# A change to a kernel

A Trainium2 kernel in raw Bass for eight cores. Each change is traced through the code before it is run; then its result is given, and at the end why.

## The inputs

From the reference program:

~~~python
kernel_name = 'mk_adj_resnorm_d2_adj_r2_c2de1d'
~~~

The reference program's inputs, by name, type and shape, before any split over the cores:

~~~text
x: float32 [128, 64, 512]
adj: float32 [64, 64]
L0_gnn_W_lang: float32 [512, 512]
L0_gnn_W_grav: float32 [512, 512]
L0_gnn_W_V: float32 [512, 512]
L0_gnn_W_O: float32 [512, 512]
L0_gnn_gate_logit: float32 []
L0_gnn_log_sigma: float32 []
L1_gnn_bias: float32 [512]
~~~

## The kernel

This version passes the check below. Parts that the changes do not touch are left out, as marked.

~~~python
from contextlib import ExitStack
import concourse.bass as bass
from concourse import mybir
CORES = 8
GRAPHS, NODES, DIM = 128, 64, 512
PART = 128
TOKENS = GRAPHS * NODES // CORES
BLOCK = 512
NB = TOKENS // BLOCK
TPB = BLOCK // PART
TILES = TOKENS // PART
DC = DIM // PART
SQUARE = 32
QUADRANTS = PART // SQUARE
WARM_UP = 8
EPS = 1e-8
LN_EPS = 1e-5
Z_FILLS = 2 * DC
M_FILL = NB * Z_FILLS
Y_FILL = M_FILL + DC
FACTORS_ON_DVE = (6, 6)
LOW_ON_DVE = 6
STEPS = ("TURN_A TURN_B SUM_1 SUM_2 SUM_3 SUM_4 SUM_5 SUM_6 SUM_7 SUM WHOLE_A WHOLE DIAG SQ SQ_MAX GRAV_ROWS "
         "SCALE_TURNED COS_ROWS DIST COS A_LANG A_GRAV DEG DEG_MAX DEG_INV FACTOR SCALED K_SUM K_TURNED").split()
ATTN_STEPS = len(STEPS)
(TURN_B, SUM, WHOLE, DIAG, SQ, SQ_MAX, SCALE_TURNED, COS_ROWS, DIST, COS, A_GRAV, DEG, DEG_MAX,
 DEG_INV, FACTOR, SCALED, K_SUM, K_TURNED) = (STEPS.index(name) + 1 for name in (
     "TURN_B SUM WHOLE DIAG SQ SQ_MAX SCALE_TURNED COS_ROWS DIST COS A_GRAV DEG DEG_MAX DEG_INV "
     "FACTOR SCALED K_SUM K_TURNED").split())
def build(nc, x, xT, adj, w_langT, w_gravT, w_v, w_oT, gate, log_sigma, bias, eyes, out):
    fp32, fp32r = mybir.dt.float32, mybir.dt.float32r
    ALU, ACT, AX = mybir.AluOpType, mybir.ActivationFunctionType, mybir.AxisListType
    x_blk = x.rearrange("(s t p) d -> s p t d", t=TPB, p=PART)
    out_tile = out.rearrange("(t p) d -> t p d", p=PART)
    with ExitStack() as ctx:
        def sb(name, shape, dt=fp32):
            return ctx.enter_context(nc.sbuf_tensor(name, shape, dt))
        def sem(name):
            return ctx.enter_context(nc.semaphore(name))
        stage = [sb(f"stage{n}", [PART, DC, DIM]) for n in range(4)]
        lang_raw, hT_raw0, grav_raw, hT_raw1 = stage
        v_raw, o_raw = lang_raw, hT_raw0
        r_blk = [grav_raw, hT_raw1]
        o_blk = [v_raw, o_raw]
        def split_pair(name):
            return sb(f"{name}_hi", [PART, DC, DIM], fp32r), sb(f"{name}_lo", [PART, DC, DIM], fp32r)
        lang_hi, lang_lo = split_pair("lang")
        grav_hi, grav_lo = split_pair("grav")
        v_hi, v_lo = split_pair("v")
        o_hi, o_lo = split_pair("o")
        hT_split = [split_pair(f"hT{b}") for b in range(NB)]
        hT_hi, hT_lo = [p[0] for p in hT_split], [p[1] for p in hT_split]
# ... lines 53 to 62 left out
        S = sb("S", [PART, 2, TPB, NODES])
        D = sb("D", [PART, 2, TPB, NODES])
        scale_turned = sb("scale_turned", [PART, 2, TPB, SQUARE])
        scale_cols = sb("scale_cols", [PART, 2, TPB, NODES])
        K = sb("K", [PART, TPB, NODES])
        K_turned = sb("K_turned", [PART, TPB, NODES])
        KT = sb("KT", [PART, TPB, PART])
        KT_hi = [sb(f"KT_hi{b}", [PART, TPB, PART], fp32r) for b in range(NB)]
        KT_lo = [sb(f"KT_lo{b}", [PART, TPB, PART], fp32r) for b in range(NB)]
        W1 = sb("W1", [PART, PART])
        W1_hi = sb("W1_hi", [PART, PART], fp32r)
        W1_lo = sb("W1_lo", [PART, PART], fp32r)
        eye = sb("eye", [PART, NODES])
        adj2 = sb("adj2", [PART, NODES])
        mask = sb("mask", [PART, NODES])
        bias_b = sb("bias_b", [PART, DIM])
        bias_hi = sb("bias_hi", [PART, DIM], fp32r)
        bias_rows = sb("bias_rows", [PART, DIM], fp32r)
        ones = sb("ones", [PART, PART], fp32r)
        scal = sb("scal", [PART, 2])
        gain = sb("gain", [PART, 2, TPB])
        wtmp = sb("wtmp", [PART, 4])
        neg_c = sb("neg_c", [PART, 1])
        scale = sb("scale", [PART, 2, TPB])
        sq_max = sb("sq_max", [PART, TPB])
        deg = sb("deg", [PART, 2, TPB])
# ... lines 89 to 97 left out
        ring = [ctx.enter_context(nc.psum_tensor(f"ring{b}", [PART, BLOCK], fp32)) for b in range(4)]
        gram = ctx.enter_context(nc.psum_tensor("gram", [PART, TPB, 2, 2, PART], fp32))
# ... lines 100 to 102 left out
        def fill_bank(n):
            if DC <= n < Z_FILLS:
                return gram_bank[n - DC]
            if n >= Y_FILL:
                return ring[(n - Y_FILL) % 2][:, :]
            return ring[n % 4][:, :]
        lang_loaded = [sem(f"lang_loaded{c}") for c in range(DC)]
        hT0_loaded = [sem(f"hT0_loaded{c}") for c in range(DC)]
        grav_loaded = [sem(f"grav_loaded{c}") for c in range(DC)]
        hT1_loaded = [sem(f"hT1_loaded{c}") for c in range(DC)]
        v_loaded = [sem(f"v_loaded{c}") for c in range(DC)]
        o_loaded = [sem(f"o_loaded{c}") for c in range(DC)]
        small_loaded = sem("small_loaded")
        x_loaded = [sem(f"x_loaded{b}") for b in range(NB)]
        out_stored = sem("out_stored")
        split_hi = sem("split_hi")
        split_lo = sem("split_lo")
        split_lo_pool = sem("split_lo_pool")
        exps_ready = sem("exps_ready")
        dve_setup = sem("dve_setup")
        pool_setup = sem("pool_setup")
        filled = sem("filled")
# ... lines 125 to 143 left out
        h1_full = sem("h1_full")
        h1_full_dve = sem("h1_full_dve")
        h1_lo_pool = sem("h1_lo_pool")
        h1_lo_dve = sem("h1_lo_dve")
        mix_filled = sem("mix_filled")
        out_ready = sem("out_ready")
        SMALL_LOADS = 6
        def ln_steps(n, t):
            return 4 * min(t, FACTORS_ON_DVE[n]) + 2 * max(t - FACTORS_ON_DVE[n], 0)
        LANG_HT0, GRAV, HT1, V = 2 * DC, 3 * DC, 4 * DC, 5 * DC
        def low_square(q, m):
            dst = KT[q * SQUARE:(q + 1) * SQUARE, :, m * SQUARE:(m + 1) * SQUARE]
            src = K_turned[m * SQUARE:(m + 1) * SQUARE, :, q % 2 * SQUARE:(q % 2 + 1) * SQUARE]
            return dst, src
        def scale_square(q, m):
            dst = scale_cols[q * SQUARE:(q + 1) * SQUARE, :, :, m % 2 * SQUARE:(m % 2 + 1) * SQUARE]
            return dst, scale_turned[m * SQUARE:(m + 1) * SQUARE, :, :, :]
        NEG_C_DONE, SETUP_DONE = 3, 15
        block = ctx.enter_context(nc.Block())
        @block.sync
        def _(sp):
            for c in range(DC):
                rows = slice(c * PART, (c + 1) * PART)
                sp.dma_start(lang_raw[:, c, :], w_langT[rows, :]).then_inc(lang_loaded[c], 16)
                sp.dma_start(hT_raw0[:, c, :], xT[0, :, c, :]).then_inc(hT0_loaded[c], 16)
            for c in range(DC):
                sp.dma_start(grav_raw[:, c, :], w_gravT[c * PART:(c + 1) * PART, :]).then_inc(grav_loaded[c], 16)
            for c in range(DC):
                sp.dma_start(hT_raw1[:, c, :], xT[1, :, c, :]).then_inc(hT1_loaded[c], 16)
            sp.dma_start(eye[:, :], eyes).then_inc(small_loaded, 16)
            for g in range(2):
                sp.dma_start(adj2[g * NODES:(g + 1) * NODES, :], adj).then_inc(small_loaded, 16)
            sp.dma_start(bias_b[:, :], bias.to_broadcast([PART, DIM])).then_inc(small_loaded, 16)
            sp.dma_start(scal[:, 0:1], gate.to_broadcast([PART, 1])).then_inc(small_loaded, 16)
            sp.dma_start(scal[:, 1:2], log_sigma.to_broadcast([PART, 1])).then_inc(small_loaded, 16)
            sp.wait_ge(split_lo, LANG_HT0)
            for c in range(DC):
                sp.dma_start(v_raw[:, c, :], w_v[c * PART:(c + 1) * PART, :]).then_inc(v_loaded[c], 16)
            for c in range(DC):
                sp.dma_start(o_raw[:, c, :], w_oT[c * PART:(c + 1) * PART, :]).then_inc(o_loaded[c], 16)
            sp.wait_ge(split_lo, GRAV)
            sp.dma_start(r_blk[0][:, :, :], x_blk[0]).then_inc(x_loaded[0], 16)
            sp.wait_ge(split_lo_pool, DC)
            sp.dma_start(r_blk[1][:, :, :], x_blk[1]).then_inc(x_loaded[1], 16)
            for t in range(TILES):
                sp.wait_ge(out_ready, t + 1)
                sp.dma_start(out_tile[t], o[t]).then_inc(out_stored, 16)
            sp.wait_ge(out_stored, 16 * TILES)
        @block.tensor
        def _(pe):
            def three_pass(dst, terms, done):
                last = None
                for n, (a_hi, a_lo, b_hi, b_lo) in enumerate(terms):
                    pe.matmul(dst, a_hi, b_hi, start=n == 0, stop=False)
                    pe.matmul(dst, a_hi, b_lo, start=False, stop=False)
                    last = pe.matmul(dst, a_lo, b_hi, start=False, stop=n == len(terms) - 1)
                last.then_inc(done, 1)
            def z_fill(b, w, j):
# ... lines 202 to 206 left out
                for k in range(DC):
                    if b == 0 and j == 0:
                        pe.wait_ge(split_lo, LANG_HT0 + k + 1)
                    if b == 1 and w == 0 and j == 0:
                        pe.wait_ge(split_lo_pool, k + 1)
                    pe.matmul(fill_bank(n), w_hi[:, k, sl], hT_hi[b][:, k, :], start=k == 0, stop=False)
                    pe.matmul(fill_bank(n), w_hi[:, k, sl], hT_lo[b][:, k, :], start=False, stop=False)
                    last = pe.matmul(fill_bank(n), w_lo[:, k, sl], hT_hi[b][:, k, :], start=False, stop=k == DC - 1)
                last.then_inc(filled, 1)
            def gram_block(b):
                pe.wait_ge(taken_lo, (b + 1) * Z_FILLS)
                if b > 0:
                    pe.wait_ge(attn_step, ATTN_STEPS * (b - 1) + WHOLE)
                for t in range(TPB):
                    sl = slice(t * PART, (t + 1) * PART)
                    for w in range(2):
                        for k in range(DC):
                            last = pe.matmul(gram[:, t, w, :, :], zT[:, k, w, 0, sl], zT[:, k, w, :, sl],
                                             start=w == 0 and k == 0, stop=k == DC - 1,
                                             skip_group_check=True)
                last.then_inc(gram_filled, 1)
            def m_fill(i):
                n = M_FILL + i
                pe.wait_ge(taken_lo, n - DC + 1)
                if i == 0:
                    pe.wait_ge(split_lo_pool, 3 * DC)
                sl = slice(i * PART, (i + 1) * PART)
                three_pass(fill_bank(n), [(v_hi[:, k, sl], v_lo[:, k, sl], o_hi[:, k, :], o_lo[:, k, :])
                                          for k in range(DC)], filled)
            def y_fill(t):
                n = Y_FILL + t
                if t >= 2:
                    pe.wait_ge(taken_lo, n - 1)
                b, sl = t // TPB, slice(t % TPB * PART, (t % TPB + 1) * PART)
                for c in range(DC):
                    if t == 0:
                        pe.wait_ge(taken_lo, M_FILL + max(c + 1, 2))
                    pe.matmul(fill_bank(n), hT_hi[b][:, c, sl], M_hi[:, c, :], start=c == 0, stop=False)
                    pe.matmul(fill_bank(n), hT_hi[b][:, c, sl], M_lo[:, c, :], start=False, stop=False)
                    last = pe.matmul(fill_bank(n), hT_lo[b][:, c, sl], M_hi[:, c, :], start=False, stop=c == DC - 1)
                last.then_inc(filled, 1)
            def attend(t):
                pe.wait_ge(kt_lo_ready, t // TPB + 1)
                pe.wait_ge(taken_lo, Y_FILL + t + 1)
                if t >= 2:
                    pe.wait_ge(residual_done, t - 1)
                b, c = t // TPB, t % TPB
                three_pass(attend_bank[t % 2], [(KT_hi[b][:, c, :], KT_lo[b][:, c, :], y_hi[t], y_lo[t])],
                           attend_filled)
            def mix(t):
                dst = mix_bank[t]
                if t == 0:
                    pe.wait_ge(dve_setup, SETUP_DONE)
                    pe.wait_ge(attn_step, ATTN_STEPS + WHOLE)
                if t >= TILES - 2:
                    pe.wait_ge(taken_lo, Y_FILL + t + 1)
                elif t >= TPB:
                    pe.wait_ge(out_ready, t - TPB + 1)
                pe.matmul(dst, ones[:, :], bias_rows[:, :], start=True, stop=False)
                if t < LOW_ON_DVE:
                    pe.wait_ge(h1_lo_pool, t + 1)
                else:
                    pe.wait_ge(h1_lo_dve, t - LOW_ON_DVE + 1)
                pe.matmul(dst, W1_hi[:, :], h1_hi[t], start=False, stop=False)
                pe.matmul(dst, W1_hi[:, :], h1_lo[t], start=False, stop=False)
                pe.matmul(dst, W1_lo[:, :], h1_hi[t], start=False, stop=True).then_inc(mix_filled, 1)
            pe.wait_ge(pool_setup, 1)
            for n in range(WARM_UP):
                pe.matmul(ring[0][:, 0:PART], KT[:, 0, :], KT[:, 0, :], start=True, stop=True)
            for k in range(DC):
                pe.wait_ge(split_hi, 2 * k + 2)
                for j in range(DC):
                    sl = slice(j * PART, (j + 1) * PART)
                    pe.matmul(fill_bank(j), lang_hi[:, k, sl], hT_hi[0][:, k, :], start=k == 0, stop=False)
                pe.wait_ge(split_lo, 2 * k + 2)
                for j in range(DC):
                    sl = slice(j * PART, (j + 1) * PART)
                    pe.matmul(fill_bank(j), lang_hi[:, k, sl], hT_lo[0][:, k, :], start=False, stop=False)
                    last = pe.matmul(fill_bank(j), lang_lo[:, k, sl], hT_hi[0][:, k, :], start=False, stop=k == DC - 1)
# ... lines 286 to 325 left out
        def _(act):
            def split(raw, hi, c, loaded):
                act.wait_ge(loaded, 16)
                act.activation(hi[:, c, :], raw[:, c, :], ACT.Copy).then_inc(split_hi, 1)
            def take(n, dst):
                act.wait_ge(filled, n + 1)
                act.activation(dst, fill_bank(n), ACT.Copy).then_inc(taken_hi, 1)
            def take_z(b, w, j):
                if b > 0 and w == 0 and j == 0:
                    act.wait_ge(gram_filled, b)
                take(b * Z_FILLS + w * DC + j, zT[:, j, w, 0, :])
            def take_m(i):
                take(M_FILL + i, M_hi[:, i, :])
            def take_y(t):
                if t == 0:
                    act.wait_ge(gram_filled, NB)
                take(Y_FILL + t, y_hi[t])
            def scale_squares(b):
                act.wait_ge(attn_step, ATTN_STEPS * b + SCALE_TURNED)
                for q in range(QUADRANTS):
                    dst, src = scale_square(q, q)
                    act.activation(dst, src, ACT.Copy).then_inc(scale_own, 1)
            def exponentials(b):
                act.wait_ge(attn_step, ATTN_STEPS * b + DIST)
                act.activation(S[:, 1, :, :], S[:, 1, :, :], ACT.Exp, scale=neg_c[:, 0:1]).then_inc(exp_ready, 1)
            def kt_squares(b):
                if b > 0:
                    act.wait_ge(kt_lo_ready, b)
                act.wait_ge(attn_step, ATTN_STEPS * b + K_TURNED)
                for q in range(QUADRANTS):
                    dst, src = low_square(q, q)
                    act.activation(dst, src, ACT.Copy).then_inc(kt_diag, 1)
            def kt_high(b):
                act.wait_ge(kt_diag, QUADRANTS * (b + 1))
                act.wait_ge(kt_off, QUADRANTS * (b + 1))
                act.activation(KT_hi[b][:, :, :], KT[:, :, :], ACT.Copy).then_inc(kt_hi_ready, 1)
            def norm(n, t, dst, src, done):
                act.activation(dst, src, ACT.Identity, bias=shift[n][:, t:t + 1],
                               scale=rstd[n][:, t:t + 1]).then_inc(done, 1)
            def h1_high(t):
                act.wait_ge(ln_step[0], ln_steps(0, t + 1))
                norm(0, t, h1_hi[t], r[t], h1_hi_ready)
            def h1_whole(t):
                norm(0, t, r[t], r[t], h1_full)
            def out_tile_norm(t):
                act.wait_ge(ln_step[1], ln_steps(1, t + 1))
                norm(1, t, o[t], mix_bank[t], out_ready)
            for c in range(DC):
                split(lang_raw, lang_hi, c, lang_loaded[c])
                split(hT_raw0, hT_hi[0], c, hT0_loaded[c])
            for c in range(DC):
                split(grav_raw, grav_hi, c, grav_loaded[c])
            for c in range(DC):
                split(hT_raw1, hT_hi[1], c, hT1_loaded[c])
            for j in range(DC):
                take_z(0, 0, j)
            act.wait_ge(small_loaded, 16 * SMALL_LOADS)
            act.activation(wtmp[:, 0:1], scal[:, 0:1], ACT.Exp, scale=-1.0).then_inc(exps_ready, 1)
            act.activation(wtmp[:, 1:2], scal[:, 1:2], ACT.Exp, scale=-2.0).then_inc(exps_ready, 1)
            for j in range(DC):
                split(v_raw, v_hi, j, v_loaded[j])
                take_z(0, 1, j)
                split(o_raw, o_hi, j, o_loaded[j])
            act.wait_ge(dve_setup, NEG_C_DONE)
            take_z(1, 0, 0)
            take_z(1, 0, 1)
# ... lines 392 to 436 left out
            out_tile_norm(5)
            out_tile_norm(6)
            out_tile_norm(7)
        @block.vector
        def _(dve):
            def split(raw, hi, lo, c, n):
                dve.wait_ge(split_hi, n + 1)
                dve.tensor_tensor(lo[:, c, :], raw[:, c, :], hi[:, c, :].bitcast(fp32), ALU.subtract)\
                    .then_inc(split_lo, 1)
            def take(n, hi, lo):
                dve.wait_ge(taken_hi, n + 1)
                dve.tensor_tensor(lo, fill_bank(n), hi.bitcast(fp32), ALU.subtract).then_inc(taken_lo, 1)
            def take_z(b, w, j):
                take(b * Z_FILLS + w * DC + j, zT[:, j, w, 0, :], zT[:, j, w, 1, :])
            def take_m(i):
                take(M_FILL + i, M_hi[:, i, :], M_lo[:, i, :])
            def take_y(t):
                take(Y_FILL + t, y_hi[t], y_lo[t])
            def small_constants():
                dve.wait_ge(small_loaded, 16 * SMALL_LOADS)
                dve.wait_ge(exps_ready, 2)
                dve.tensor_scalar(wtmp[:, 2:3], wtmp[:, 0:1], 1.0, None, ALU.add).then_inc(dve_setup, 1)
                dve.tensor_copy(bias_hi[:, :], bias_b[:, :]).then_inc(dve_setup, 1)
                dve.tensor_scalar(neg_c[:, :], wtmp[:, 1:2], -0.5, None, ALU.mult).then_inc(dve_setup, 1)
                dve.wait_ge(dve_setup, 3)
                dve.reciprocal(wtmp[:, 3:4], wtmp[:, 2:3]).then_inc(dve_setup, 1)
                dve.tensor_tensor(mask[:, :], adj2[:, :], eye[:, :], ALU.mult).then_inc(dve_setup, 1)
                dve.wait_ge(dve_setup, 5)
                dve.tensor_copy(gain[:, 0, :], wtmp[:, 3:4].to_broadcast([PART, TPB])).then_inc(dve_setup, 1)
                dve.tensor_tensor(mask[:, :], adj2[:, :], mask[:, :], ALU.subtract).then_inc(dve_setup, 1)
                dve.tensor_tensor(adj2[:, :], adj2[:, :], adj2[:, :], ALU.mult).then_inc(dve_setup, 1)
                dve.wait_ge(dve_setup, 8)
                dve.wait_ge(pool_setup, 7)
                dve.tensor_scalar(gain[:, 1, :], gain[:, 0, :], -1.0, 1.0, ALU.mult, ALU.add).then_inc(dve_setup, 1)
                for g in range(2):
                    rows = slice(g * NODES, (g + 1) * NODES)
                    dve.tensor_tensor(W1[rows, rows], adj2[rows, :], eye[rows, :], ALU.add).then_inc(dve_setup, 1)
                dve.tensor_copy(bias_rows[0:1, :], bias_b[0:1, :]).then_inc(dve_setup, 1)
                dve.wait_ge(dve_setup, 12)
                dve.tensor_tensor(bias_rows[SQUARE:SQUARE + 1, :], bias_b[SQUARE:SQUARE + 1, :],
                                  bias_hi[SQUARE:SQUARE + 1, :].bitcast(fp32), ALU.subtract).then_inc(dve_setup, 1)
                dve.tensor_copy(W1_hi[:, :], W1[:, :]).then_inc(dve_setup, 1)
                dve.wait_ge(dve_setup, 14)
                dve.tensor_tensor(W1_lo[:, :], W1[:, :], W1_hi[:, :].bitcast(fp32), ALU.subtract)\
                    .then_inc(dve_setup, 1)
            eye_b = eye[:, :].unsqueeze(1).to_broadcast([PART, 2 * TPB, NODES])
            mask_t = mask[:, :].unsqueeze(1).to_broadcast([PART, TPB, NODES])
            def over_cols(v):
                return v.unsqueeze(2).to_broadcast([PART, v.shape[1], NODES])
            S_all = S[:, :, :, :].rearrange("p w t n -> p (w t) n")
            D_all = D[:, :, :, :].rearrange("p w t n -> p (w t) n")
            scale_all = scale[:, :, :].rearrange("p w t -> p (w t)")
            deg_all = deg[:, :, :].rearrange("p w t -> p (w t)")
            gain_all = gain[:, :, :].rearrange("p w t -> p (w t)")
            def attn(b, step):
                dve.wait_ge(attn_step, ATTN_STEPS * b + step)
            def turn_gram(b):
                dve.wait_ge(gram_filled, b + 1)
                for g in range(2):
                    rows = slice(g * NODES, (g + 1) * NODES)
                    dve.transpose(turned[rows, :, :, :], gram[rows, :, :, 1, rows]).then_inc(attn_step, 1)
            def sum_gram(b):
                attn(b, TURN_B)
                for q in range(QUADRANTS):
                    g, rows = q // 2, slice(q * SQUARE, (q + 1) * SQUARE)
                    for c in range(2):
                        mirror = slice((2 * g + c) * SQUARE, (2 * g + c + 1) * SQUARE)
                        cols, turned_cols = slice(c * SQUARE, (c + 1) * SQUARE), slice(
                            q % 2 * SQUARE, (q % 2 + 1) * SQUARE)
                        dve.tensor_tensor(S[rows, :, :, cols].rearrange("p w t n -> p t w n"),
                                          gram[rows, :, :, 0, mirror], turned[mirror, :, :, turned_cols],
                                          ALU.add).then_inc(attn_step, 1)
            def whole_gram(b):
                attn(b, SUM)
                for g in range(2):
                    rows = slice(g * NODES, (g + 1) * NODES)
                    S_rows = S[rows, :, :, :].rearrange("p w t n -> p t w n")
                    dve.tensor_tensor(S_rows, gram[rows, :, :, 1, rows], S_rows, ALU.add).then_inc(attn_step, 1)
            def diagonal(b):
                attn(b, WHOLE)
                dve.tensor_tensor(D_all, S_all, eye_b, ALU.mult).then_inc(attn_step, 1)
            def squares(b):
                attn(b, DIAG)
                dve.reduce_sum(scale_all, D_all, AX.X).then_inc(attn_step, 1)
            def distance_rows(b):
                attn(b, SQ)
                dve.tensor_scalar(sq_max[:, :], scale[:, 0, :], EPS * EPS, None, ALU.max).then_inc(attn_step, 1)
                dve.scalar_tensor_tensor(S[:, 1, :, :], S[:, 1, :, :], -2.0, over_cols(scale[:, 1, :]),
                                         ALU.mult, ALU.add).then_inc(attn_step, 1)
            def scale_rows(b):
                dve.wait_ge(rnorm_ready, b + 1)
                dve.transpose(scale_turned[:, :, :, :].rearrange("p w t n -> p (w t) n"),
                              scale_all.unsqueeze(2).to_broadcast([PART, 2 * TPB, SQUARE])).then_inc(attn_step, 1)
                dve.tensor_tensor(S[:, 0, :, :], S[:, 0, :, :], over_cols(scale[:, 0, :]), ALU.mult)\
                    .then_inc(attn_step, 1)
            def column_factors(b):
                attn(b, SCALE_TURNED)
                for q in range(QUADRANTS):
                    dst, src = scale_square(q, q ^ 1)
                    dve.tensor_copy(dst, src).then_inc(scale_off, 1)
            def scale_columns(b):
                dve.wait_ge(scale_off, QUADRANTS * (b + 1))
                dve.wait_ge(scale_own, QUADRANTS * (b + 1))
                attn(b, COS_ROWS)
                dve.tensor_tensor(S[:, 1, :, :], scale_cols[:, 1, :, :], S[:, 1, :, :], ALU.add)\
                    .then_inc(attn_step, 1)
                dve.tensor_tensor(S[:, 0, :, :], scale_cols[:, 0, :, :], S[:, 0, :, :], ALU.mult)\
                    .then_inc(attn_step, 1)
            def mask_cosines(b):
                attn(b, COS)
                dve.scalar_tensor_tensor(S[:, 0, :, :], S[:, 0, :, :], 0.0, mask_t, ALU.max, ALU.mult)\
                    .then_inc(attn_step, 1)
            def mask_gaussians(b):
                dve.wait_ge(exp_ready, b + 1)
                dve.scalar_tensor_tensor(S[:, 1, :, :], S[:, 1, :, :], 1.0, mask_t, ALU.min, ALU.mult)\
                    .then_inc(attn_step, 1)
            def degrees(b):
                attn(b, A_GRAV)
                dve.reduce_sum(deg_all, S_all, AX.X).then_inc(attn_step, 1)
            def degrees_max(b):
                attn(b, DEG)
                dve.tensor_scalar(deg_all, deg_all, EPS, None, ALU.max).then_inc(attn_step, 1)
            def degrees_inverse(b):
                attn(b, DEG_MAX)
                dve.reciprocal(deg_all, deg_all).then_inc(attn_step, 1)
            def row_factors(b):
                attn(b, DEG_INV)
                dve.tensor_tensor(deg_all, deg_all, gain_all, ALU.mult).then_inc(attn_step, 1)
            def scale_kernels(b):
                attn(b, FACTOR)
                dve.tensor_tensor(S_all, S_all, over_cols(deg_all), ALU.mult).then_inc(attn_step, 1)
            def sum_kernels(b):
                attn(b, SCALED)
                dve.tensor_tensor(K[:, :, :], S[:, 0, :, :], S[:, 1, :, :], ALU.add).then_inc(attn_step, 1)
            def turn_weights(b):
                attn(b, K_SUM)
                if b > 0:
                    dve.wait_ge(kt_diag, QUADRANTS * b)
                dve.transpose(K_turned[:, :, :], K[:, :, :]).then_inc(attn_step, 1)
            def kt_squares(b):
                if b > 0:
                    dve.wait_ge(kt_hi_ready, b)
                attn(b, K_TURNED)
                for q in range(QUADRANTS):
                    dst, src = low_square(q, q ^ 1)
                    dve.tensor_copy(dst, src).then_inc(kt_off, 1)
            def kt_low(b):
                dve.wait_ge(kt_hi_ready, b + 1)
                dve.tensor_tensor(KT_lo[b][:, :, :], KT[:, :, :], KT_hi[b][:, :, :].bitcast(fp32), ALU.subtract)\
                    .then_inc(kt_lo_ready, 1)
            def mean_variance(n, t):
                dve.wait_ge(sums[n], t + 1)
                dve.bn_aggr(mv[n][:, t, :], st[n][:, t, :]).then_inc(moments[n], 1)
                if t >= FACTORS_ON_DVE[n]:
                    dve.wait_ge(moments[n], t + 1)
                    dve.tensor_scalar(var_e[n][:, t:t + 1], mv[n][:, t, 1:2], LN_EPS, None, ALU.add)\
                        .then_inc(late[n], 1)
                    dve.tensor_scalar(neg_m[n][:, t:t + 1], mv[n][:, t, 0:1], -1.0, None, ALU.mult)\
                        .then_inc(late[n], 1)
            def residual(t):
                if t % TPB == 0:
                    dve.wait_ge(x_loaded[t // TPB], 16)
                dve.wait_ge(attend_filled, t + 1)
                dve.tensor_tensor(r[t], attend_bank[t % 2], r[t], ALU.add).then_inc(residual_done, 1)
            def residual_sums(t):
                dve.wait_ge(residual_done, t + 1)
                dve.bn_stats(st[0][:, t, :], r[t]).then_inc(sums[0], 1)
            def mix_sums(t):
                dve.wait_ge(mix_filled, t + 1)
                dve.bn_stats(st[1][:, t, :], mix_bank[t]).then_inc(sums[1], 1)
            def h1_whole(t):
                dve.wait_ge(ln_step[0], ln_steps(0, t + 1))
                dve.tensor_scalar(h1_late[t - LOW_ON_DVE][:, :], r[t], rstd[0][:, t:t + 1], shift[0][:, t:t + 1],
                                  ALU.mult, ALU.add).then_inc(h1_full_dve, 1)
            def h1_low(t):
                dve.wait_ge(h1_hi_ready, t + 1)
                dve.wait_ge(h1_full_dve, t - LOW_ON_DVE + 1)
                dve.tensor_tensor(h1_lo[t], h1_late[t - LOW_ON_DVE][:, :], h1_hi[t].bitcast(fp32), ALU.subtract)\
                    .then_inc(h1_lo_dve, 1)
            for c in range(DC):
                split(lang_raw, lang_hi, lang_lo, c, 2 * c)
                split(hT_raw0, hT_hi[0], hT_lo[0], c, 2 * c + 1)
            for c in range(DC):
                split(grav_raw, grav_hi, grav_lo, c, LANG_HT0 + c)
            for j in range(DC):
                take_z(0, 0, j)
            small_constants()
            for j in range(DC):
                take_z(0, 1, j)
            turn_gram(0)
            take_z(1, 0, 0)
            sum_gram(0)
            whole_gram(0)
# ... lines 630 to 729 left out
        @block.gpsimd
        def _(pool):
            def split(raw, hi, lo, c, n):
                pool.wait_ge(split_hi, n + 1)
                pool.tensor_tensor(lo[:, c, :], raw[:, c, :], hi[:, c, :].bitcast(fp32), ALU.subtract)\
                    .then_inc(split_lo_pool, 1)
            def inverse_norms(b):
                pool.wait_ge(attn_step, ATTN_STEPS * b + SQ_MAX)
                pool.tensor_tensor(scale[:, 0, :], sq_max[:, :], minus_half[:, :], ALU.pow).then_inc(rnorm_ready, 1)
            def norm_factors(n, t):
                sl = slice(t, t + 1)
                step = ln_steps(n, t)
                if t < FACTORS_ON_DVE[n]:
                    pool.wait_ge(moments[n], t + 1)
                    pool.tensor_tensor(var_e[n][:, sl], mv[n][:, t, 1:2], ln_eps[:, :], ALU.add).then_inc(ln_step[n], 1)
                    pool.tensor_tensor(neg_m[n][:, sl], mv[n][:, t, 0:1], minus_one[:, :], ALU.mult)\
                        .then_inc(ln_step[n], 1)
                    pool.wait_ge(ln_step[n], step + 1)
                    step += 2
                else:
                    pool.wait_ge(late[n], 2 * (t - FACTORS_ON_DVE[n] + 1))
                pool.tensor_tensor(rstd[n][:, sl], var_e[n][:, sl], minus_half[:, 0:1], ALU.pow)\
                    .then_inc(ln_step[n], 1)
                pool.wait_ge(ln_step[n], step + 1)
                pool.tensor_tensor(shift[n][:, sl], neg_m[n][:, sl], rstd[n][:, sl], ALU.mult).then_inc(ln_step[n], 1)
            def h1_low(t):
                pool.wait_ge(h1_hi_ready, t + 1)
                pool.wait_ge(h1_full, t + 1)
                pool.tensor_tensor(h1_lo[t], r[t], h1_hi[t].bitcast(fp32), ALU.subtract).then_inc(h1_lo_pool, 1)
            pool.memset(KT[:, :, :], 0.0).then_inc(pool_setup, 1)
            pool.memset(W1[:, :], 0.0).then_inc(pool_setup, 1)
            pool.memset(minus_half[:, :], -0.5).then_inc(pool_setup, 1)
            pool.memset(bias_rows[:, :].bitcast(fp32), 0.0).then_inc(pool_setup, 1)
            pool.memset(ones[:, :].bitcast(fp32), 1.0).then_inc(pool_setup, 1)
            pool.memset(ln_eps[:, :], LN_EPS).then_inc(pool_setup, 1)
            pool.memset(minus_one[:, :], -1.0).then_inc(pool_setup, 1)
            pool.wait_ge(pool_setup, 7)
            for c in range(DC):
                split(hT_raw1, hT_hi[1], hT_lo[1], c, GRAV + c)
            for c in range(DC):
                split(v_raw, v_hi, v_lo, c, HT1 + 2 * c)
                split(o_raw, o_hi, o_lo, c, HT1 + 2 * c + 1)
            inverse_norms(0)
            inverse_norms(1)
            norm_factors(0, 0)
            h1_low(0)
            norm_factors(0, 1)
            norm_factors(0, 2)
# ... lines 778 to 795 left out
def kernel(x, adj, L0_gnn_W_lang, L0_gnn_W_grav, L0_gnn_W_V, L0_gnn_W_O, L0_gnn_gate_logit,
           L0_gnn_log_sigma, L1_gnn_bias):
    import numpy as np
    import concourse.bacc as bacc
    from concourse.bass_utils import run_bass_kernel_spmd
    x = np.ascontiguousarray(x).reshape(CORES, TOKENS, DIM)
    xT = np.ascontiguousarray(x.reshape(CORES, NB, BLOCK, DC, PART).transpose(0, 1, 4, 3, 2))
    shared = {
        "adj": np.ascontiguousarray(adj),
        "w_langT": np.ascontiguousarray(np.asarray(L0_gnn_W_lang).T),
        "w_gravT": np.ascontiguousarray(np.asarray(L0_gnn_W_grav).T),
        "w_v": np.ascontiguousarray(L0_gnn_W_V),
        "w_oT": np.ascontiguousarray(np.asarray(L0_gnn_W_O).T),
        "gate": np.asarray(L0_gnn_gate_logit).reshape(1, 1),
        "log_sigma": np.asarray(L0_gnn_log_sigma).reshape(1, 1),
        "bias": np.ascontiguousarray(L1_gnn_bias).reshape(1, DIM),
        "eyes": np.concatenate([np.eye(NODES, dtype=np.float32)] * (PART // NODES)),
    }
    arrays = [{"x": x[c], "xT": xT[c], **shared} for c in range(CORES)]
    nc = bacc.Bacc("TRN2", target_bir_lowering=False, num_devices=1)
    aps = {n: nc.dram_tensor(n, a.shape, mybir.dt.from_np(a.dtype), kind="ExternalInput").ap()
           for n, a in arrays[0].items()}
    aps["out"] = nc.dram_tensor("out", (TOKENS, DIM), mybir.dt.float32, kind="ExternalOutput").ap()
# ... lines 819 to 822 left out
~~~

## The check

Each version is built for the chip and then run in the instruction-level simulator with its race detector on. The run must end, and the outputs must be finite and agree with the reference within bounds. A version can fail by a data race, a semaphore race, a deadlock, NaN or inf, wrong values, a read of memory that it has not written, or a refusal by the build. The simulator fills memory that was never written with NaN and refuses most reads of bytes that still belong to an earlier tile.

## Change 1, to the kernel above

~~~diff
--- before.py
+++ after.py
@@ -13,6 +13,7 @@
 SQUARE = 32
 QUADRANTS = PART // SQUARE
 WARM_UP = 8
+SMALL_COLS = 2 * NODES + 2
 EPS = 1e-8
 LN_EPS = 1e-5
 Z_FILLS = 2 * DC
@@ -27,7 +28,7 @@
  DEG_INV, FACTOR, SCALED, K_SUM, K_TURNED) = (STEPS.index(name) + 1 for name in (
      "TURN_B SUM WHOLE DIAG SQ SQ_MAX SCALE_TURNED COS_ROWS DIST COS A_GRAV DEG DEG_MAX DEG_INV "
      "FACTOR SCALED K_SUM K_TURNED").split())
-def build(nc, x, xT, adj, w_langT, w_gravT, w_v, w_oT, gate, log_sigma, bias, eyes, out):
+def build(nc, x, xT, w_langT, w_gravT, w_v, w_oT, small, bias, out):
     fp32, fp32r = mybir.dt.float32, mybir.dt.float32r
     ALU, ACT, AX = mybir.AluOpType, mybir.ActivationFunctionType, mybir.AxisListType
     x_blk = x.rearrange("(s t p) d -> s p t d", t=TPB, p=PART)
@@ -72,14 +73,15 @@
         W1 = sb("W1", [PART, PART])
         W1_hi = sb("W1_hi", [PART, PART], fp32r)
         W1_lo = sb("W1_lo", [PART, PART], fp32r)
-        eye = sb("eye", [PART, NODES])
+        small_in = sb("small_in", [PART, SMALL_COLS])
+        eye, adj_in = small_in[:, 0:NODES], small_in[:, NODES:2 * NODES]
+        gate_in, sigma_in = small_in[:, 2 * NODES:2 * NODES + 1], small_in[:, 2 * NODES + 1:SMALL_COLS]
         adj2 = sb("adj2", [PART, NODES])
         mask = sb("mask", [PART, NODES])
         bias_b = sb("bias_b", [PART, DIM])
         bias_hi = sb("bias_hi", [PART, DIM], fp32r)
         bias_rows = sb("bias_rows", [PART, DIM], fp32r)
         ones = sb("ones", [PART, PART], fp32r)
-        scal = sb("scal", [PART, 2])
         gain = sb("gain", [PART, 2, TPB])
         wtmp = sb("wtmp", [PART, 4])
         neg_c = sb("neg_c", [PART, 1])
@@ -113,6 +115,8 @@
         v_loaded = [sem(f"v_loaded{c}") for c in range(DC)]
         o_loaded = [sem(f"o_loaded{c}") for c in range(DC)]
         small_loaded = sem("small_loaded")
+        bias_loaded = sem("bias_loaded")
+        lang_hi_ready = sem("lang_hi_ready")
         x_loaded = [sem(f"x_loaded{b}") for b in range(NB)]
         out_stored = sem("out_stored")
         split_hi = sem("split_hi")
@@ -147,10 +151,10 @@
         h1_lo_dve = sem("h1_lo_dve")
         mix_filled = sem("mix_filled")
         out_ready = sem("out_ready")
-        SMALL_LOADS = 6
         def ln_steps(n, t):
             return 4 * min(t, FACTORS_ON_DVE[n]) + 2 * max(t - FACTORS_ON_DVE[n], 0)
-        LANG_HT0, GRAV, HT1, V = 2 * DC, 3 * DC, 4 * DC, 5 * DC
+        LANG_HT0, GRAV = 2 * DC, 3 * DC
+        HI_HT0, HI_GRAV, HI_HT1 = DC, 2 * DC, 3 * DC
         def low_square(q, m):
             dst = KT[q * SQUARE:(q + 1) * SQUARE, :, m * SQUARE:(m + 1) * SQUARE]
             src = K_turned[m * SQUARE:(m + 1) * SQUARE, :, q % 2 * SQUARE:(q % 2 + 1) * SQUARE]
@@ -158,24 +162,20 @@
         def scale_square(q, m):
             dst = scale_cols[q * SQUARE:(q + 1) * SQUARE, :, :, m % 2 * SQUARE:(m % 2 + 1) * SQUARE]
             return dst, scale_turned[m * SQUARE:(m + 1) * SQUARE, :, :, :]
-        NEG_C_DONE, SETUP_DONE = 3, 15
+        NEG_C_DONE, SCALARS_DONE = 2, 5
+        POOL_CONSTANTS, POOL_SETUP_DONE = 7, 17
         block = ctx.enter_context(nc.Block())
         @block.sync
         def _(sp):
             for c in range(DC):
                 rows = slice(c * PART, (c + 1) * PART)
                 sp.dma_start(lang_raw[:, c, :], w_langT[rows, :]).then_inc(lang_loaded[c], 16)
-                sp.dma_start(hT_raw0[:, c, :], xT[0, :, c, :]).then_inc(hT0_loaded[c], 16)
             for c in range(DC):
                 sp.dma_start(grav_raw[:, c, :], w_gravT[c * PART:(c + 1) * PART, :]).then_inc(grav_loaded[c], 16)
             for c in range(DC):
-                sp.dma_start(hT_raw1[:, c, :], xT[1, :, c, :]).then_inc(hT1_loaded[c], 16)
-            sp.dma_start(eye[:, :], eyes).then_inc(small_loaded, 16)
-            for g in range(2):
-                sp.dma_start(adj2[g * NODES:(g + 1) * NODES, :], adj).then_inc(small_loaded, 16)
-            sp.dma_start(bias_b[:, :], bias.to_broadcast([PART, DIM])).then_inc(small_loaded, 16)
-            sp.dma_start(scal[:, 0:1], gate.to_broadcast([PART, 1])).then_inc(small_loaded, 16)
-            sp.dma_start(scal[:, 1:2], log_sigma.to_broadcast([PART, 1])).then_inc(small_loaded, 16)
+                sp.dma_start(hT_raw1[:, c, :], xT[1, c]).then_inc(hT1_loaded[c], 16)
+            for row in (0, SQUARE):
+                sp.dma_start(bias_b[row:row + 1, :], bias).then_inc(bias_loaded, 16)
             sp.wait_ge(split_lo, LANG_HT0)
             for c in range(DC):
                 sp.dma_start(v_raw[:, c, :], w_v[c * PART:(c + 1) * PART, :]).then_inc(v_loaded[c], 16)
@@ -256,7 +256,7 @@
             def mix(t):
                 dst = mix_bank[t]
                 if t == 0:
-                    pe.wait_ge(dve_setup, SETUP_DONE)
+                    pe.wait_ge(pool_setup, POOL_SETUP_DONE)
                     pe.wait_ge(attn_step, ATTN_STEPS + WHOLE)
                 if t >= TILES - 2:
                     pe.wait_ge(taken_lo, Y_FILL + t + 1)
@@ -274,7 +274,8 @@
             for n in range(WARM_UP):
                 pe.matmul(ring[0][:, 0:PART], KT[:, 0, :], KT[:, 0, :], start=True, stop=True)
             for k in range(DC):
-                pe.wait_ge(split_hi, 2 * k + 2)
+                pe.wait_ge(lang_hi_ready, k + 1)
+                pe.wait_ge(split_hi, k + 1)
                 for j in range(DC):
                     sl = slice(j * PART, (j + 1) * PART)
                     pe.matmul(fill_bank(j), lang_hi[:, k, sl], hT_hi[0][:, k, :], start=k == 0, stop=False)
@@ -371,17 +372,20 @@
                 act.wait_ge(ln_step[1], ln_steps(1, t + 1))
                 norm(1, t, o[t], mix_bank[t], out_ready)
             for c in range(DC):
-                split(lang_raw, lang_hi, c, lang_loaded[c])
+                act.dma_start(hT_raw0[:, c, :], xT[0, c]).then_inc(hT0_loaded[c], 16)
+                if c == 0:
+                    act.dma_start(small_in[:, :], small).then_inc(small_loaded, 16)
+            for c in range(DC):
                 split(hT_raw0, hT_hi[0], c, hT0_loaded[c])
+            act.wait_ge(small_loaded, 16)
+            act.activation(wtmp[:, 0:1], gate_in, ACT.Exp, scale=-1.0).then_inc(exps_ready, 1)
+            act.activation(wtmp[:, 1:2], sigma_in, ACT.Exp, scale=-2.0).then_inc(exps_ready, 1)
             for c in range(DC):
                 split(grav_raw, grav_hi, c, grav_loaded[c])
-            for c in range(DC):
-                split(hT_raw1, hT_hi[1], c, hT1_loaded[c])
             for j in range(DC):
                 take_z(0, 0, j)
-            act.wait_ge(small_loaded, 16 * SMALL_LOADS)
-            act.activation(wtmp[:, 0:1], scal[:, 0:1], ACT.Exp, scale=-1.0).then_inc(exps_ready, 1)
-            act.activation(wtmp[:, 1:2], scal[:, 1:2], ACT.Exp, scale=-2.0).then_inc(exps_ready, 1)
+            for c in range(DC):
+                split(hT_raw1, hT_hi[1], c, hT1_loaded[c])
             for j in range(DC):
                 split(v_raw, v_hi, j, v_loaded[j])
                 take_z(0, 1, j)
@@ -440,8 +444,14 @@
         @block.vector
         def _(dve):
             def split(raw, hi, lo, c, n):
-                dve.wait_ge(split_hi, n + 1)
+                dve.wait_ge(split_hi, n)
                 dve.tensor_tensor(lo[:, c, :], raw[:, c, :], hi[:, c, :].bitcast(fp32), ALU.subtract)\
+                    .then_inc(split_lo, 1)
+            def split_lang(c):
+                dve.wait_ge(lang_loaded[c], 16)
+                dve.tensor_copy(lang_hi[:, c, :], lang_raw[:, c, :]).then_inc(lang_hi_ready, 1)
+                dve.wait_ge(lang_hi_ready, c + 1)
+                dve.tensor_tensor(lang_lo[:, c, :], lang_raw[:, c, :], lang_hi[:, c, :].bitcast(fp32), ALU.subtract)\
                     .then_inc(split_lo, 1)
             def take(n, hi, lo):
                 dve.wait_ge(taken_hi, n + 1)
@@ -452,34 +462,17 @@
                 take(M_FILL + i, M_hi[:, i, :], M_lo[:, i, :])
             def take_y(t):
                 take(Y_FILL + t, y_hi[t], y_lo[t])
-            def small_constants():
-                dve.wait_ge(small_loaded, 16 * SMALL_LOADS)
+            def gate_and_width():
                 dve.wait_ge(exps_ready, 2)
                 dve.tensor_scalar(wtmp[:, 2:3], wtmp[:, 0:1], 1.0, None, ALU.add).then_inc(dve_setup, 1)
-                dve.tensor_copy(bias_hi[:, :], bias_b[:, :]).then_inc(dve_setup, 1)
                 dve.tensor_scalar(neg_c[:, :], wtmp[:, 1:2], -0.5, None, ALU.mult).then_inc(dve_setup, 1)
+                dve.wait_ge(dve_setup, 1)
+                dve.reciprocal(wtmp[:, 3:4], wtmp[:, 2:3]).then_inc(dve_setup, 1)
                 dve.wait_ge(dve_setup, 3)
-                dve.reciprocal(wtmp[:, 3:4], wtmp[:, 2:3]).then_inc(dve_setup, 1)
-                dve.tensor_tensor(mask[:, :], adj2[:, :], eye[:, :], ALU.mult).then_inc(dve_setup, 1)
-                dve.wait_ge(dve_setup, 5)
                 dve.tensor_copy(gain[:, 0, :], wtmp[:, 3:4].to_broadcast([PART, TPB])).then_inc(dve_setup, 1)
-                dve.tensor_tensor(mask[:, :], adj2[:, :], mask[:, :], ALU.subtract).then_inc(dve_setup, 1)
-                dve.tensor_tensor(adj2[:, :], adj2[:, :], adj2[:, :], ALU.mult).then_inc(dve_setup, 1)
-                dve.wait_ge(dve_setup, 8)
-                dve.wait_ge(pool_setup, 7)
+                dve.wait_ge(dve_setup, 4)
                 dve.tensor_scalar(gain[:, 1, :], gain[:, 0, :], -1.0, 1.0, ALU.mult, ALU.add).then_inc(dve_setup, 1)
-                for g in range(2):
-                    rows = slice(g * NODES, (g + 1) * NODES)
-                    dve.tensor_tensor(W1[rows, rows], adj2[rows, :], eye[rows, :], ALU.add).then_inc(dve_setup, 1)
-                dve.tensor_copy(bias_rows[0:1, :], bias_b[0:1, :]).then_inc(dve_setup, 1)
-                dve.wait_ge(dve_setup, 12)
-                dve.tensor_tensor(bias_rows[SQUARE:SQUARE + 1, :], bias_b[SQUARE:SQUARE + 1, :],
-                                  bias_hi[SQUARE:SQUARE + 1, :].bitcast(fp32), ALU.subtract).then_inc(dve_setup, 1)
-                dve.tensor_copy(W1_hi[:, :], W1[:, :]).then_inc(dve_setup, 1)
-                dve.wait_ge(dve_setup, 14)
-                dve.tensor_tensor(W1_lo[:, :], W1[:, :], W1_hi[:, :].bitcast(fp32), ALU.subtract)\
-                    .then_inc(dve_setup, 1)
-            eye_b = eye[:, :].unsqueeze(1).to_broadcast([PART, 2 * TPB, NODES])
+            eye_b = eye.unsqueeze(1).to_broadcast([PART, 2 * TPB, NODES])
             mask_t = mask[:, :].unsqueeze(1).to_broadcast([PART, TPB, NODES])
             def over_cols(v):
                 return v.unsqueeze(2).to_broadcast([PART, v.shape[1], NODES])
@@ -514,6 +507,7 @@
                     dve.tensor_tensor(S_rows, gram[rows, :, :, 1, rows], S_rows, ALU.add).then_inc(attn_step, 1)
             def diagonal(b):
                 attn(b, WHOLE)
+                dve.wait_ge(small_loaded, 16)
                 dve.tensor_tensor(D_all, S_all, eye_b, ALU.mult).then_inc(attn_step, 1)
             def squares(b):
                 attn(b, DIAG)
@@ -544,6 +538,7 @@
                     .then_inc(attn_step, 1)
             def mask_cosines(b):
                 attn(b, COS)
+                dve.wait_ge(pool_setup, POOL_CONSTANTS + 3)
                 dve.scalar_tensor_tensor(S[:, 0, :, :], S[:, 0, :, :], 0.0, mask_t, ALU.max, ALU.mult)\
                     .then_inc(attn_step, 1)
             def mask_gaussians(b):
@@ -561,6 +556,7 @@
                 dve.reciprocal(deg_all, deg_all).then_inc(attn_step, 1)
             def row_factors(b):
                 attn(b, DEG_INV)
+                dve.wait_ge(dve_setup, SCALARS_DONE)
                 dve.tensor_tensor(deg_all, deg_all, gain_all, ALU.mult).then_inc(attn_step, 1)
             def scale_kernels(b):
                 attn(b, FACTOR)
@@ -614,13 +610,13 @@
                 dve.tensor_tensor(h1_lo[t], h1_late[t - LOW_ON_DVE][:, :], h1_hi[t].bitcast(fp32), ALU.subtract)\
                     .then_inc(h1_lo_dve, 1)
             for c in range(DC):
-                split(lang_raw, lang_hi, lang_lo, c, 2 * c)
-                split(hT_raw0, hT_hi[0], hT_lo[0], c, 2 * c + 1)
-            for c in range(DC):
-                split(grav_raw, grav_hi, grav_lo, c, LANG_HT0 + c)
+                split_lang(c)
+                split(hT_raw0, hT_hi[0], hT_lo[0], c, c + 1)
+            for c in range(DC):
+                split(grav_raw, grav_hi, grav_lo, c, HI_HT0 + c + 1)
+            gate_and_width()
             for j in range(DC):
                 take_z(0, 0, j)
-            small_constants()
             for j in range(DC):
                 take_z(0, 1, j)
             turn_gram(0)
@@ -733,6 +729,33 @@
                 pool.wait_ge(split_hi, n + 1)
                 pool.tensor_tensor(lo[:, c, :], raw[:, c, :], hi[:, c, :].bitcast(fp32), ALU.subtract)\
                     .then_inc(split_lo_pool, 1)
+            def masks_and_mix_weights():
+                pool.wait_ge(pool_setup, POOL_CONSTANTS)
+                pool.wait_ge(small_loaded, 16)
+                pool.tensor_tensor(mask[:, :], adj_in, eye, ALU.mult).then_inc(pool_setup, 1)
+                pool.tensor_tensor(adj2[:, :], adj_in, adj_in, ALU.mult).then_inc(pool_setup, 1)
+                pool.wait_ge(pool_setup, POOL_CONSTANTS + 2)
+                pool.tensor_tensor(mask[:, :], adj_in, mask[:, :], ALU.subtract).then_inc(pool_setup, 1)
+                for g in range(2):
+                    rows = slice(g * NODES, (g + 1) * NODES)
+                    pool.wait_ge(pool_setup, POOL_CONSTANTS + 3 + g)
+                    pool.tensor_tensor(W1[rows, rows], adj2[rows, :], eye[rows, :], ALU.add).then_inc(pool_setup, 1)
+                pool.wait_ge(pool_setup, POOL_CONSTANTS + 5)
+                pool.tensor_copy(W1_hi[:, :], W1[:, :]).then_inc(pool_setup, 1)
+                pool.wait_ge(pool_setup, POOL_CONSTANTS + 6)
+                pool.tensor_tensor(W1_lo[:, :], W1[:, :], W1_hi[:, :].bitcast(fp32), ALU.subtract)\
+                    .then_inc(pool_setup, 1)
+            def bias_terms():
+                low = slice(SQUARE, SQUARE + 1)
+                pool.wait_ge(bias_loaded, 32)
+                pool.wait_ge(split_lo_pool, DC)
+                pool.tensor_copy(bias_rows[0:1, :], bias_b[0:1, :]).then_inc(pool_setup, 1)
+                pool.wait_ge(pool_setup, POOL_CONSTANTS + 8)
+                pool.tensor_copy(bias_hi[low, :], bias_b[low, :]).then_inc(pool_setup, 1)
+                pool.wait_ge(pool_setup, POOL_CONSTANTS + 9)
+                pool.tensor_tensor(bias_rows[low, :], bias_b[low, :], bias_hi[low, :].bitcast(fp32), ALU.subtract)\
+                    .then_inc(pool_setup, 1)
+                pool.wait_ge(pool_setup, POOL_SETUP_DONE)
             def inverse_norms(b):
                 pool.wait_ge(attn_step, ATTN_STEPS * b + SQ_MAX)
                 pool.tensor_tensor(scale[:, 0, :], sq_max[:, :], minus_half[:, :], ALU.pow).then_inc(rnorm_ready, 1)
@@ -763,12 +786,13 @@
             pool.memset(ones[:, :].bitcast(fp32), 1.0).then_inc(pool_setup, 1)
             pool.memset(ln_eps[:, :], LN_EPS).then_inc(pool_setup, 1)
             pool.memset(minus_one[:, :], -1.0).then_inc(pool_setup, 1)
-            pool.wait_ge(pool_setup, 7)
-            for c in range(DC):
-                split(hT_raw1, hT_hi[1], hT_lo[1], c, GRAV + c)
-            for c in range(DC):
-                split(v_raw, v_hi, v_lo, c, HT1 + 2 * c)
-                split(o_raw, o_hi, o_lo, c, HT1 + 2 * c + 1)
+            masks_and_mix_weights()
+            for c in range(DC):
+                split(hT_raw1, hT_hi[1], hT_lo[1], c, HI_GRAV + c)
+            bias_terms()
+            for c in range(DC):
+                split(v_raw, v_hi, v_lo, c, HI_HT1 + 2 * c)
+                split(o_raw, o_hi, o_lo, c, HI_HT1 + 2 * c + 1)
             inverse_norms(0)
             inverse_norms(1)
             norm_factors(0, 0)
@@ -799,17 +823,18 @@
     import concourse.bacc as bacc
     from concourse.bass_utils import run_bass_kernel_spmd
     x = np.ascontiguousarray(x).reshape(CORES, TOKENS, DIM)
-    xT = np.ascontiguousarray(x.reshape(CORES, NB, BLOCK, DC, PART).transpose(0, 1, 4, 3, 2))
+    xT = np.ascontiguousarray(x.reshape(CORES, NB, BLOCK, DC, PART).transpose(0, 1, 3, 4, 2))
+    two = PART // NODES
+    scalars = [np.full((PART, 1), np.asarray(v).reshape(()), dtype=np.float32)
+               for v in (L0_gnn_gate_logit, L0_gnn_log_sigma)]
     shared = {
-        "adj": np.ascontiguousarray(adj),
         "w_langT": np.ascontiguousarray(np.asarray(L0_gnn_W_lang).T),
         "w_gravT": np.ascontiguousarray(np.asarray(L0_gnn_W_grav).T),
         "w_v": np.ascontiguousarray(L0_gnn_W_V),
         "w_oT": np.ascontiguousarray(np.asarray(L0_gnn_W_O).T),
-        "gate": np.asarray(L0_gnn_gate_logit).reshape(1, 1),
-        "log_sigma": np.asarray(L0_gnn_log_sigma).reshape(1, 1),
+        "small": np.concatenate([np.tile(np.eye(NODES, dtype=np.float32), (two, 1)), np.tile(np.asarray(adj), (two, 1)),
+                                 *scalars], axis=1),
         "bias": np.ascontiguousarray(L1_gnn_bias).reshape(1, DIM),
-        "eyes": np.concatenate([np.eye(NODES, dtype=np.float32)] * (PART // NODES)),
     }
     arrays = [{"x": x[c], "xT": xT[c], **shared} for c in range(CORES)]
     nc = bacc.Bacc("TRN2", target_bir_lowering=False, num_devices=1)
~~~

### Trace

1. The diff, in order.
- Constants: `SMALL_COLS = 2 * NODES + 2` = 130. `build` loses `adj, gate, log_sigma, eyes` and gains `small`.
- Buffers: `small_in` [128,130] replaces `eye` and `scal`; `eye`, `adj_in`, `gate_in`, `sigma_in` become views of it.
- Semaphores: `bias_loaded` and `lang_hi_ready` are new. Count constants: `HI_HT0, HI_GRAV, HI_HT1` = 4, 8, 12; `NEG_C_DONE, SCALARS_DONE` = 2, 5; `POOL_CONSTANTS, POOL_SETUP_DONE` = 7, 17.
- Sync: hT0 loads and the small loads go; bias loads only rows 0 and 32; `xT[1, c]` is the new index.
- PE: `mix(0)` waits on `pool_setup`; the first fill waits on `lang_hi_ready` and `split_hi`.
- ACT: issues the hT0 and small DMAs, loses the lang split, runs the exps earlier, and moves the hT1 splits after `take_z(0, 0, j)`.
- DVE: `split_lang`, `split` with `n` in place of `n + 1`, `gate_and_width`, and waits in `diagonal`, `mask_cosines`, `row_factors`.
- Pool: `masks_and_mix_weights`, `bias_terms`, new split offsets.
- Host: xT transposed (0,1,3,4,2); `small` packed.

2. Host shapes. The xT transpose gives [8, NB=2, DC=4, PART=128, BLOCK=512], so `xT[0, c]` is [128,512], partition = feature within chunk c, as before. It matches `hT_raw0[:, c, :]`. `small` is [128, 64+64+1+1] = [128,130], equal to `SMALL_COLS`; each half of 64 partitions carries the eye and adj, which the former loads also gave. `"bias"` is (1,512), matching `bias_b[row:row + 1, :]`. The line that calls `build` is left out (`kernel` is partly left out); the printed keys match the parameters by name and by order.

3. Does `split_hi` still count the right splits? ACT increments: hT0 c gives 1..4, grav 5..8, hT1 9..12, then v0 13, o0 14, up to o3 20.
- DVE waits `split_hi >= n`: hT0 with n = c+1 gives 1..4; grav with `HI_HT0 + c + 1` gives 5..8.
- Pool waits `n + 1`: hT1 with `HI_GRAV + c` gives 9..12; v and o with `HI_HT1 + 2 * c` and one more give 13 and 14 at first, 19 and 20 at last.
All agree with the producing split, and only ACT increments it.

4. Lang path. `lang_hi[:, c, :]` is written by DVE after `dve.wait_ge(lang_loaded[c], 16)`, then read by DVE after `dve.wait_ge(lang_hi_ready, c + 1)`. That wait covers the same-engine read-after-write the Trainium skill warns about. PE at k waits `lang_hi_ready >= k+1` and `split_hi >= k+1` for the high parts, then `split_lo >= 2k+2`; DVE posts lang c as 2c+1 and hT0 c as 2c+2. For k=0: 2; k=2: 6; k=3: 8. The fp32r output by `tensor_copy` on DVE is the form the old bias copy used. Closed.

5. Reuse of the stage buffers. Could `v_raw` land on `lang_raw` while it is read? `sp.wait_ge(split_lo, LANG_HT0)` needs 8: all four lang subtractions (the copies come before them) and all four hT0 subtractions, each of which waited for ACT's read. The hT0 DMA from the ACT queue is also ordered through `hT0_loaded`, ACT's split, `split_hi`, and DVE. `r_blk[0]` waits 12 for grav; `r_blk[1]` waits `split_lo_pool >= 4`, which is hT1. Ordered.

6. Can the new ACT order block? ACT: four hT0 splits, `small_loaded` 16 (one DMA), exps, grav splits, `take_z(0,0,j)`. The takes need PE's first fill, which needs DVE's first eight `split_lo`. DVE needs only DMAs and ACT's hT0 splits for those. DVE's `gate_and_width` waits `exps_ready >= 2`, posted by ACT before grav. DVE's takes then follow ACT's takes. Pool's hT1 splits wait for ACT's hT1 splits, which follow the takes of block 0, lang; those need nothing from Pool beyond `pool_setup >= 1`. The v loads need only `split_lo` 8. In `z_fill` (partly left out) the printed waits, `LANG_HT0 + k + 1` and `split_lo_pool` k+1, are met by the DVE grav splits and Pool hT1 splits. No cycle.

7. `dve_setup` by hand: sum 1, `neg_c` 2, reciprocal 3, gain[0] 4, gain[1] 5. Reciprocal waits 1 (its input). gain[0] waits 3; gain[1] waits 4. `NEG_C_DONE` = 2 is the `neg_c` post on DVE's FIFO, and ACT waits for it before block 1's takes, hence before `exponentials`. `row_factors` waits 5 before `gain_all`. Correct.

8. `pool_setup` by hand: memsets 1..7; wait 7; mask 8, adj2 9; wait 9; mask rewritten 10; g=0 waits 10, posts 11; g=1 waits 11, posts 12; W1_hi waits 12, posts 13; W1_lo waits 13, posts 14. Bias: row 0 posts 15, wait 15; bias_hi posts 16, wait 16; row 32 posts 17, wait 17. Equal to `POOL_SETUP_DONE`. Each later read of a Pool output stands behind a wait, so the Q7 core-order hazard of the Trainium skill is covered. `mask_cosines` waits 10; post 11 cannot be issued before 10 is seen, so mask is final. `mask_gaussians` follows it on the same queue. The `pool_setup >= 1` wait of PE still meets KT's memset.

9. Does anything now read unwritten bytes? `bias_b` has only rows 0 and 32 written, and Pool reads just `[0:1]` and `[32:33]`; `bias_hi` is written and read only at row 32. `bias_rows` was zeroed by memset 4. `bias_loaded` 32 is the full count of two DMAs. `W1` was zeroed by memset 2 before the two blocks. `eye` has readers on DVE (`diagonal` waits `small_loaded` 16) and Pool (waits it too); ACT waits before `gate_in`, `sigma_in`. Nothing unwritten is seen.

10. Operand rules. Pool instructions touch SBUF only, with starts 0, 32 and 64; both inputs share a quadrant. Pool already writes fp32r lows by `tensor_tensor`; `tensor_copy` on Pool to fp32r is new as a form, and the Trainium skill lists `tensor_copy` among its operations without a dtype bar. ACT may issue plain DMAs, fp32 to fp32. SBUF grows by 520 − 264 = 256 bytes per partition; the total cannot be formed with declarations left out.

11. `mix(0)` waits 17, covering ones, bias rows and both W1 parts. The values are the same formulas: mask = adj − adj·eye, W1 = adj² + eye, low = bias − rounded bias.

12. Weighing: no fault found. The riskiest new access is PE's read of `lang_hi`, now written by DVE, closed by `pe.wait_ge(lang_hi_ready, k + 1)`; next is mask from Pool, closed by `dve.wait_ge(pool_setup, POOL_CONSTANTS + 3)`. Residual doubt lies in the builder's view of Pool's fp32r copy and in the unseen space. The forecast is a pass.

Verdict before the run: it passes the check (chance of passing: 88 in 100).

### Result

The version passed the check. It also gave the right result on a Trainium2 chip.

## Why change 1 passed

A near version failed with a data race:

~~~text
RaceCondition: Serialization hazard (Pool instruction with Q7 core 4 reading SBUF partitions 64-79 then Pool instruction with Q7 core 0 reading SBUF partitions 64-79): the earlier instruction is Pool instruction #15 and engine Pool is only synchronized with Pool instructions through #14 when the current instruction issues; two Q7 cores both reading, or both writing, the same 16 SBUF partitions at the same time can corrupt data and hang the Pool engine (seen on trn2 hardware). Make the Pool engine wait for the earlier instruction's completion before it issues the current one.
Earlier instruction:
[cut]
~~~

From that version to this one:

~~~diff
--- before.py
+++ after.py
@@ -739,4 +739,5 @@
                 for g in range(2):
                     rows = slice(g * NODES, (g + 1) * NODES)
+                    pool.wait_ge(pool_setup, POOL_CONSTANTS + 3 + g)
                     pool.tensor_tensor(W1[rows, rows], adj2[rows, :], eye[rows, :], ALU.add).then_inc(pool_setup, 1)
                 pool.wait_ge(pool_setup, POOL_CONSTANTS + 5)
@@ -748,9 +749,12 @@
                 low = slice(SQUARE, SQUARE + 1)
                 pool.wait_ge(bias_loaded, 32)
+                pool.wait_ge(split_lo_pool, DC)
                 pool.tensor_copy(bias_rows[0:1, :], bias_b[0:1, :]).then_inc(pool_setup, 1)
+                pool.wait_ge(pool_setup, POOL_CONSTANTS + 8)
                 pool.tensor_copy(bias_hi[low, :], bias_b[low, :]).then_inc(pool_setup, 1)
                 pool.wait_ge(pool_setup, POOL_CONSTANTS + 9)
                 pool.tensor_tensor(bias_rows[low, :], bias_b[low, :], bias_hi[low, :].bitcast(fp32), ALU.subtract)\
                     .then_inc(pool_setup, 1)
+                pool.wait_ge(pool_setup, POOL_SETUP_DONE)
             def inverse_norms(b):
                 pool.wait_ge(attn_step, ATTN_STEPS * b + SQ_MAX)
~~~

The riskiest place is the W1 pair in `masks_and_mix_weights`. The mask rewrite starts at partition 0, so core 4 reads `adj_in` on partitions 64-79. The g=1 add starts at partition 64, so core 0 reads `adj2` and `eye` on those same partitions. No data passes between the two, so no data dependence asks for a wait.

The rule comes from the message: two Q7 cores reading, or writing, the same 16 partitions at once can corrupt data and hang the Pool engine. That the cores count from the operand's start is a settled fact.

The line that keeps it right is `pool.wait_ge(pool_setup, POOL_CONSTANTS + 3 + g)`. At g=0 it waits for 10, the rewrite's own post; at g=1 for 11, the first add.

The near version lacked it. The last Pool wait before the adds was for 9, covering adj2 but not the rewrite. That fits "#15" and "only synchronized with Pool instructions through #14"; the message's names for the two are cut, but the printed code leaves one pair: only the g=1 add starts at partition 64, and of the Pool instructions before it that read partitions 64-79, only the rewrite is not covered by the wait for 9.

In `bias_terms`, whose low row starts at partition 32, `split_lo_pool` at `DC` and `POOL_SETUP_DONE` separate it from the full-height splits before and after. No run shows those waits removed separately: not run.

The trace in hindsight. The forecast was right. Step 8 decided it: its counts (10 before g=0, 11 before g=1, 17 at the end) are correct. Its reason was incomplete, though: "Each later read of a Pool output stands behind a wait" covers only reads of written data, whereas the near version failed on two reads with no data passed between them. Step 8 also left out the `split_lo_pool` wait of `DC` = 4 in `bias_terms`, and step 12 ranked other accesses as riskiest.

The result settles step 10's doubt over Pool's fp32r copy and the unseen SBUF total. Steps 2 and 6 rested partly on left-out lines.

To carry over. When elementwise work moves to Pool with operands that start at different partitions, check that a completion wait or an explicit drain separates any two instructions whose shifted core maps have different cores both reading, or both writing, the same 16 partitions, even where no data passes between them.
